# A change to a kernel

A Trainium2 kernel in raw Bass for eight cores. Each change is traced through the code before it is run; then its result is given, and at the end why.

## The inputs

From the reference program:

~~~python
kernel_name = 'mk_seq_postln_d1_jaxref_1024_b21275'
def setup_inputs(seed: int = 0):
    np.random.seed(seed)
    _w = jnp.asarray
    def _L0_attn_setup():
        import jax, jax.numpy as jnp
        import numpy as np
        B, S, D, K = (4, 4096, 1024, 64)
        key = jax.random.key(seed)
        kx, kq, kk, kv, ko = jax.random.split(key, 5)
        scale = 1.0 / np.sqrt(D)
        return {'x': jax.random.normal(kx, (B, S, D), dtype=jnp.float32), 'Wq': jax.random.uniform(kq, (K, D), dtype=jnp.float32, minval=-scale, maxval=scale), 'Wk': jax.random.uniform(kk, (K, D), dtype=jnp.float32, minval=-scale, maxval=scale), 'Wv': jax.random.uniform(kv, (K, D), dtype=jnp.float32, minval=-scale, maxval=scale), 'Wo': jax.random.uniform(ko, (D, K), dtype=jnp.float32, minval=-1.0 / np.sqrt(K), maxval=1.0 / np.sqrt(K))}
    _L0_attn_in = _L0_attn_setup()
    def _L0_ffn_setup():
        import jax, jax.numpy as jnp
        import numpy as np
        B, S, H, E, K, F = (4, 2048, 1024, 8, 512, 4096)
        key = jax.random.key(seed)
        k0, k1, k2, k3 = jax.random.split(key, 4)
        sc = lambda d: 1.0 / np.sqrt(d).astype(np.float32)
        return {'x': jax.random.normal(k0, (B, S, H), jnp.float32), 'Wg': jax.random.normal(k1, (E, H), jnp.float32) * sc(H), 'W1': jax.random.normal(k2, (E, H, F), jnp.float32) * sc(H), 'b1': jnp.zeros((E, F), jnp.float32), 'W2': jax.random.normal(k3, (E, F, H), jnp.float32) * sc(F), 'b2': jnp.zeros((E, H), jnp.float32)}
    _L0_ffn_in = _L0_ffn_setup()
    _d = {
        "L0_attn_x": _L0_attn_in["x"],
        "L0_attn_Wq": _L0_attn_in["Wq"],
        "L0_attn_Wk": _L0_attn_in["Wk"],
        "L0_attn_Wv": _L0_attn_in["Wv"],
        "L0_attn_Wo": _L0_attn_in["Wo"],
        "L0_ffn_Wg": _L0_ffn_in["Wg"],
        "L0_ffn_W1": _L0_ffn_in["W1"],
        "L0_ffn_b1": _L0_ffn_in["b1"],
        "L0_ffn_W2": _L0_ffn_in["W2"],
        "L0_ffn_b2": _L0_ffn_in["b2"],
    }
    _x0 = _d["L0_attn_x"]
    _d["L0_attn_x"] = jax.random.normal(jax.random.fold_in(jax.random.key(seed), 1), (8, 2048, 1024), dtype=_x0.dtype)
    del _x0
    return _d
~~~

## The kernel

This version passes the check below. Parts that the changes do not touch are left out, as marked.

~~~python
import numpy as np
import ml_dtypes
import concourse.bass as bass
import concourse.mybir as mybir
from concourse.bass_utils import run_bass_kernel_spmd
from contextlib import ExitStack
F32 = mybir.dt.float32
BF16 = mybir.dt.bfloat16
I32 = mybir.dt.int32
AF = mybir.ActivationFunctionType
ALU = mybir.AluOpType
IOA = bass.IndirectOffsetOnAxis
AX = mybir.AxisListType.X
S = 2048
D = 1024
HT = 8
E = 8
F = 4096
FT = 32
QD = 64
KSEL = 512
NCH = S // 128
NG = 4
NS = KSEL // 128
EPS = 1e-5
ROUNDS = 10
RING = 14
NPC = 16
T_FFN = FT + 2 * (3 + NS)
V_FFN = 2 * NS
S_ORDER = [[0, 1, 2, 3], [2, 3, 0, 1]]
AM_OFF = [0, 512, 896, 1152]
EARLY = 6
def piece_done(gi):
    e, k = divmod(gi, NPC)
    if k < 8:
        return e * T_FFN + 4 * (k + 1)
    hh, q = divmod(k - 8, 4)
    base = e * T_FFN + FT + hh * (3 + NS)
    return base + (q + 1 if q < 3 else 3 + NS)
def out_done(e, hh, i):
    return e * T_FFN + FT + hh * (3 + NS) + 3 + i + 1
def build_program():
    nc = bass.Bass("TRN2", target_bir_lowering=False)
    def din(name, shape, dt=F32):
        return nc.dram_tensor(name, shape, dt, kind="ExternalInput").ap()
# ... lines 47 to 55 left out
    b2_d = din("b2", [E, D])
# ... lines 57 to 59 left out
    out_d = nc.dram_tensor("out", [S, D], F32, kind="ExternalOutput").ap()
    x1acc = nc.dram_tensor("x1acc", [S, D], F32, kind="Internal").ap()
    x1bf = nc.dram_tensor("x1bf", [S, D], BF16, kind="Internal").ap()
    with ExitStack() as st_:
        def sb(name, shape, dt=F32):
            return st_.enter_context(nc.sbuf_tensor(name, shape, dt))
        def sem(name):
            return st_.enter_context(nc.semaphore(name))
        big0 = sb("big0", [128, FT * 512], BF16)
        ring = sb("ring", [128, RING, 4096], BF16)
        exT2 = [sb(f"exT{i}", [128, HT * KSEL], BF16) for i in range(2)]
        exg = sb("exg", [128, NS, D], BF16)
        outsb = sb("outsb", [128, NS, D], F32)
        pick_a = sb("pick_a", [128, NCH, 128], BF16)
        def h1T(k_):
            return big0[:, k_ * KSEL:(k_ + 1) * KSEL]
        slot = [ring[:, i, :].rearrange("p (j f) -> p j f", j=HT) for i in range(RING)]
        xTf = [big0[:, 8192 * i:8192 * (i + 1)].bitcast(F32).rearrange(
            "p (k t) -> p k t", k=HT) for i in range(2)]
        xTb = [exT2[i][:].rearrange("p (k t) -> p k t", k=HT) for i in range(2)]
        def two_slots(i):
            return ring[:, i:i + 2, :].rearrange("p s f -> p (s f)").bitcast(F32)
        xn = [outsb[:]] + [two_slots(i).rearrange("p (c d) -> p c d", d=D)
                           for i in (8, 10, 12)]
        x2 = ring[:, 2:10, :].rearrange("p s f -> p (s f)").bitcast(F32).rearrange(
            "p (c d) -> p c d", d=D)
        xsel = [t.bitcast(F32).rearrange("p (c d) -> p c d", d=D)
                for t in (exg[:].rearrange("p s d -> p (s d)"), exT2[0][:])]
        pre_f = two_slots(6)
        wkvq_f = pre_f[:, 0:1536]
        woT_f = pre_f[0:QD, 1536:2560]
        woN_f = pre_f[:, 2560:3072].rearrange("p (k m) -> p k m", k=HT)
        part = [pre_f[:, 3072 + 128 * i:3200 + 128 * i] for i in range(2)]
        pre_b = exg[:].rearrange("p s d -> p (s d)")
# ... lines 94 to 117 left out
        ones_b = sb("ones_b", [1, 128], BF16)
# ... lines 119 to 150 left out
        slot_a = sb("slot_a", [128, NCH, E], BF16)
        slot_b = sb("slot_b", [128, NCH, E], BF16)
        pick_b = sb("pick_b", [128, NCH, NS], BF16)
        pay = sb("pay", [128, NCH, NS, 5], BF16)
        dg = sb("dg", [128, NS, 5])
        gsum = sb("gsum", [128, NS])
        G2 = [sb(f"G{i}", [128, NS]) for i in range(2)]
        idx2 = [sb(f"idx{i}", [128, NS], I32) for i in range(2)]
        b1f = sb("b1f", [128, E, FT])
        b2bf2 = [sb(f"b2bf{i}", [1, D], BF16) for i in range(2)]
        cb = sb("cb_s", [128, 1060], BF16)
        cf = sb("cf_s", [128, 128])
        cns = sb("cns", [128, 2])
        step_s = sb("step_s", [128, ROUNDS, 8], I32)
        identb = cb[:, 0:128]
        cmask = cb[:, 128:640]
        same = cb[:, 640:768]
        before = cb[:, 768:896]
        ids_sb = cb[:, 896:928].rearrange("p (c t) -> p c t", t=2)
        iota_s = cb[:, 928:1060]
        identf = cf[:]
        C_EPS = cns[:, 0:1]
        C_NEG = cns[0:QD, 1:2]
# ... lines 174 to 184 left out
        bank = [st_.enter_context(nc.psum_tensor(f"bank{i}", [128, 512], F32))
# ... lines 186 to 197 left out
        PS4 = [bank[2], bank[3], bank[0], bank[1]]
# ... lines 199 to 205 left out
        s_xn = [sem(f"s_xn{g}") for g in range(NG)]
# ... lines 207 to 219 left out
        s_q = sem("s_q")
        s_gx = sem("s_gx")
# ... lines 222 to 235 left out
        s_lgx = sem("s_lgx")
        s_del = sem("s_del")
        s_x1p = sem("s_x1p")
        s_sq = sem("s_sq")
        s_var = sem("s_var")
        s_ln = sem("s_ln")
        s_rstd = sem("s_rstd")
        s_nmr = sem("s_nmr")
        s_lgm = sem("s_lgm")
        s_esm = sem("s_esm")
        s_sm = sem("s_sm")
        s_norm = sem("s_norm")
        s_x1b = sem("s_x1b")
        s_x1st = sem("s_x1st")
        s_probT = sem("s_probT")
        s_cnt = sem("s_cnt")
        s_sum = sem("s_sum")
        s_tot = sem("s_tot")
        s_base = sem("s_base")
        s_slot = sem("s_slot")
        s_slotT = sem("s_slotT")
        s_pick = sem("s_pick")
        s_disp = sem("s_disp")
        s_idx = sem("s_idx")
        s_gat = sem("s_gat")
        s_ext = sem("s_ext")
        s_exe = sem("s_exe")
        s_wld = [sem(f"s_wld{i}") for i in range(RING)]
        s_b2p = [sem("s_b2a"), sem("s_b2b")]
        s_tffn = sem("s_tffn")
        s_vffn = sem("s_vffn")
        s_affn = sem("s_affn")
        s_gsc = sem("s_gsc")
        s_x2ld = [sem(f"s_x2ld{i}") for i in range(NCH)]
        s_var2 = sem("s_var2")
        s_ln2 = sem("s_ln2")
        s_rstd2 = sem("s_rstd2")
        s_shift2 = sem("s_shift2")
        s_norm2 = sem("s_norm2")
        s_ost = sem("s_ost")
        s_xsel = sem("s_xsel")
        s_fvar = sem("s_fvar")
        s_fln = sem("s_fln")
# ... lines 279 to 283 left out
        block = st_.enter_context(nc.Block())
        @block.sync
        def _(sync):
            def load_xT(g):
                if g >= 2:
                    sync.wait_ge(s_gx, g - 1)
                sync.dma_start(out=xTf[g % 2].rearrange("p k t -> p (k t)"),
                               in_=xT_d[g]).then_inc(s_xT[g], 16)
            def load_xn(g):
                sync.dma_start(
                    out=xn[g],
                    in_=x_d[512 * g:512 * (g + 1), :].rearrange("(c p) d -> p c d", p=128),
                ).then_inc(s_xn[g], 16)
            sync.dma_start(out=wg_f.rearrange("p k e -> p (k e)"),
                           in_=wg_d).then_inc(s_wg, 16)
            sync.dma_start(out=wkvq_f, in_=wkvq_d).then_inc(s_wkvq, 16)
            for h, s_half in ((0, s_xT[0]), (1, s_xTh)):
                sync.dma_start(
                    out=xTf[0][:, 4 * h:4 * h + 4, :].rearrange("p k t -> p (k t)"),
                    in_=xT_d[0, :, 2048 * h:2048 * (h + 1)]).then_inc(s_half, 16)
            sync.dma_start(out=cb[:], in_=cb_d).then_inc(s_cst, 16)
            sync.dma_start(out=woN_f.rearrange("p k m -> p (k m)"),
                           in_=woN_d).then_inc(s_woN, 16)
            load_xT(1)
            sync.dma_start(out=woT_f, in_=woT_d).then_inc(s_woT, 16)
            sync.dma_start(out=cf[:], in_=cf_d).then_inc(s_cst, 16)
            load_xn(0)
            load_xT(2)
            load_xn(1)
            load_xT(3)
            load_xn(2)
            load_xn(3)
            for g in range(NG):
                sync.wait_ge(s_norm, 4 * (g + 1))
                sync.dma_start(
                    out=x1acc[512 * g:512 * (g + 1), :].rearrange("(c p) d -> p c d", p=128),
                    in_=xn[g]).then_inc(s_x1st, 16)
            sync.wait_ge(s_gsc, 16 * NS * (E - 1))
            for c in range(NCH):
                if c % 2 == 0:
                    sync.wait_ge(s_tffn, piece_done((E - 1) * NPC + 2 + c // 2))
                sync.dma_start(out=x2[:, c, :],
                               in_=x1acc[128 * c:128 * (c + 1), :]).then_inc(s_x2ld[c], 16)
            for c in range(NCH):
                sync.wait_ge(s_norm2, c + 1)
                sync.dma_start(out=out_d[128 * c:128 * (c + 1), :],
                               in_=x2[:, c, :]).then_inc(s_ost, 16)
            sync.wait_ge(s_ost, 16 * NCH)
        @block.gpsimd
        def _(gpsimd):
            def wload(gi):
                e, k = divmod(gi, NPC)
                if gi >= RING:
                    gpsimd.wait_ge(s_tffn, piece_done(gi - RING))
                src = w1_d[e, k] if k < 8 else w2_d[e, (k - 8) // 4, (k - 8) % 4]
                gpsimd.dma_start(out=ring[:, gi % RING, :],
                                 in_=src).then_inc(s_wld[gi % RING], 16)
            def gathers(e):
                gpsimd.wait_ge(s_idx, e + 1)
                if e > 0:
                    gpsimd.wait_ge(s_ext, NS * e)
                for sN in range(NS):
                    gpsimd.indirect_dma_start(
                        exg[:, sN, :], None,
                        x1bf, IOA(idx2[e % 2][:, sN:sN + 1], 0),
                    ).then_inc(s_gat, 16)
            def b2load(e):
                if e >= 2:
                    gpsimd.wait_ge(s_tffn, out_done(e - 2, 1, NS - 1))
                gpsimd.dma_start(out=b2bf2[e % 2][:],
                                 in_=b2_d[e:e + 1, :]).then_inc(s_b2p[e % 2], 16)
            def scatter_adds(e):
                if e > 0:
                    gpsimd.wait_ge(s_gsc, 16 * NS * e)
                gpsimd.wait_ge(s_vffn, e * V_FFN + V_FFN)
                for sN in range(NS):
                    gpsimd.indirect_dma_start(
                        x1acc, IOA(idx2[e % 2][:, sN:sN + 1], 0),
                        outsb[:, sN, :], None,
                        compute_op=ALU.add,
                    ).then_inc(s_gsc, 16)
            gpsimd.wait_ge(s_woT, 16)
            gpsimd.tensor_copy(woT_b, woT_f).then_inc(s_woTb, 1)
            b2load(0)
            b2load(1)
            def cast_hi(g):
                gpsimd.wait_ge(s_xT[g], 16)
                gpsimd.wait_ge(s_xTc, g)
                if g >= 2:
                    gpsimd.wait_ge(s_q, g - 1)
                gpsimd.tensor_copy(xTb[g % 2][:, 4:8, :],
                                   xTf[g % 2][:, 4:8, :]).then_inc(s_xTc, 1)
            def norm(g):
                gpsimd.wait_ge(s_nmr, g + 1)
                for c in range(4 * g, 4 * g + 4):
                    gpsimd.tensor_scalar(xn[g][:, c % 4, :], xn[g][:, c % 4, :],
                                         rstd1[:, c:c + 1], nmr1[:, c:c + 1],
                                         ALU.mult, ALU.add).then_inc(s_norm, 1)
                gpsimd.wait_ge(s_norm, 4 * (g + 1))
                gpsimd.dma_start(
                    out=x1bf[512 * g:512 * (g + 1), :].rearrange("(c p) d -> p c d", p=128),
                    in_=xn[g]).then_inc(s_x1b, 16)
            cast_hi(1)
            cast_hi(2)
            norm(0)
            cast_hi(3)
            norm(1)
            gpsimd.wait_ge(s_xn[3], 16)
            wload(0)
            wload(1)
            norm(2)
            wload(2)
            wload(3)
            norm(3)
            wload(4)
            wload(5)
            gpsimd.wait_ge(s_x1b, 16 * NG)
            gathers(0)
            wload(6)
            wload(7)
            gpsimd.wait_ge(s_x1st, 16 * NG)
            for gi in range(8, RING):
                wload(gi)
            for gi in range(RING, E * NPC):
                e, k = divmod(gi - RING, NPC)
                wload(gi)
                if k == 0 and e > 0:
                    scatter_adds(e - 1)
                if k == 3 and e + 1 < E:
                    gathers(e + 1)
                if k == 12 and e + 2 < E:
                    b2load(e + 2)
            gpsimd.wait_ge(s_ext, NS * E)
            gpsimd.wait_ge(s_gsc, 16 * NS * (E - 1))
            for sN in range(NS):
                gpsimd.indirect_dma_start(
                    xsel[sN // 2][:, sN % 2, :], None,
                    x1acc, IOA(idx2[(E - 1) % 2][:, sN:sN + 1], 0),
                ).then_inc(s_xsel, 16)
            gpsimd.wait_ge(s_ost, 16 * NCH)
            for i in range(NS):
                sN = S_ORDER[1][i]
                gpsimd.wait_ge(s_fnorm, i + 1)
                gpsimd.indirect_dma_start(
                    out_d, IOA(idx2[(E - 1) % 2][:, sN:sN + 1], 0),
                    outsb[:, sN, :], None,
                ).then_inc(s_fout, 16)
            gpsimd.wait_ge(s_fout, 16 * NS)
        @block.tensor
        def _(tensor):
            def mm_kv(g, lo, hi):
                for kt in range(lo, hi):
                    mm = tensor.matmul(bank[0][:], wkvq_b[:, kt, 0:128], xTb[g % 2][:, kt, :],
                                       start=False, stop=(kt == HT - 1))
                return mm
            def mm_q(g, lo, hi):
                for kt in range(lo, hi):
                    mm = tensor.matmul(bank[1][0:QD, :], wkvq_b[:, kt, 128:192],
                                       xTb[g % 2][:, kt, :],
                                       start=False, stop=(kt == HT - 1))
                return mm
            def bias_kv():
                tensor.matmul(bank[0][:], kbias[:], one_row[:], start=True, stop=False)
            def bias_q():
                tensor.matmul(bank[1][0:QD, :], ones_b[0:1, 0:QD], one_row[:],
                              start=True, stop=False)
            def t_kv(g):
                tensor.wait_ge(s_feat, 2 * g - 1)
                tensor.wait_ge(s_vb, g)
                if g >= 2:
                    tensor.wait_ge(s_x1p, 4 * (g - 2) + 1)
                bias_kv()
                tensor.wait_ge(s_xTb, g + 1)
                mm_kv(g, 0, 4)
                tensor.wait_ge(s_xTc, g + 1)
                mm_kv(g, 4, HT).then_inc(s_kv, 1)
            def t_q(g):
                tensor.wait_ge(s_feat, 2 * g)
                bias_q()
                mm_q(g, 0, HT).then_inc(s_q, 1)
            def t_gate(g):
                if g > 0:
                    tensor.wait_ge(s_part, g)
                    tensor.wait_ge(s_amb, 4 * g)
                for kt in range(HT):
                    for c in range(4):
                        mm = tensor.matmul(gx_ps[32 * c:32 * (c + 1), :], wg_c[:, kt, :],
                                           xTf[g % 2][:, kt, 128 * c:128 * (c + 1)],
                                           start=(kt == 0), stop=(kt == HT - 1))
                mm.then_inc(s_gx, 1)
            def t_am(g):
                tensor.wait_ge(s_feat, 2 * g + 2)
# ... lines 476 to 479 left out
                for c in range(4):
                    mm = tensor.transpose(kvt_ps[:, 128 * c:128 * (c + 1)],
                                          KVb[:, 128 * c:128 * (c + 1)], identb)
                mm.then_inc(s_kvt, 1)
                for j in range(4):
                    mm = tensor.matmul(am_ps[j], KVb[0:QD, 128 * j:128 * (j + 1)],
                                       Qb[g % 2][:, 128 * j:512],
                                       start=True, stop=True)
                mm.then_inc(s_am, 1)
            def t_num(g):
                if g > 0:
# ... lines 491 to 496 left out
                for j in range(4):
                    n = 128 * (4 - j)
                    mm = tensor.matmul(bank[5][0:QD + 1, 128 * j:512], kvt[:, j, 64:129],
                                       amb[:, AM_OFF[j]:AM_OFF[j] + n],
                                       start=(g == 0 and j == 0), stop=(j == 3))
                mm.then_inc(s_num, 1)
                for c in range(4):
                    mm = tensor.matmul(st_ps, kvt[:, c, 0:QD],
                                       kvt[:, c, 64:129], start=(c == 0), stop=(c == 3))
                mm.then_inc(s_st, 1)
            def t_gd(g):
                if g + 1 < NG:
                    tensor.wait_ge(s_feat, 2 * g + 4)
                tensor.wait_ge(s_part, g + 1)
                tensor.transpose(xt_ps, part[g % 2], identf)
                tensor.wait_ge(s_numf, g + 1)
                for c in range(4):
                    mm = tensor.matmul(gd_ps[:, c, :], num_f[:, 128 * c:128 * (c + 1)], gw_e[:],
                                       start=True, stop=True)
                mm.then_inc(s_gd, 1)
            def t_delta(g, c, b):
                tensor.matmul(bank[b][:], num_b[:, 128 * c:128 * (c + 1)],
                              woT_b[:, 0:512], start=True, stop=True)
                tensor.matmul(bank[b + 1][:], num_b[:, 128 * c:128 * (c + 1)],
                              woT_b[:, 512:1024], start=True, stop=True).then_inc(s_del, 1)
            tensor.wait_ge(s_init, 1)
            tensor.wait_ge(s_wgs, 1)
            tensor.matmul(wm_ps, mean_w, wg_s[:], start=True, stop=True).then_inc(s_wgm, 1)
            tensor.wait_ge(s_wb, 1)
            bias_kv()
# ... lines 527 to 531 left out
            mm_kv(0, 4, HT).then_inc(s_kv, 1)
            mm_q(0, 4, HT).then_inc(s_q, 1)
            tensor.wait_ge(s_wgc, 1)
            t_gate(0)
            tensor.wait_ge(s_woN, 16)
            for kt in range(HT):
                mm = tensor.matmul(gw_ps, woN_f[:, kt, :], wg_c[:, kt, 0:E],
                                   start=(kt == 0), stop=(kt == HT - 1))
            mm.then_inc(s_gw, 1)
            tensor.wait_ge(s_cst, 32)
            t_am(0)
# ... lines 543 to 572 left out
            for r in range(ROUNDS):
                tensor.wait_ge(s_cnt, r + 1)
                tensor.matmul(bank[3][:, 0:8], same, cnt[:],
                              start=True, stop=True).then_inc(s_sum, 1)
            tensor.wait_ge(s_tot, 1)
            tensor.matmul(bank[3][:, 0:2], before, tot[:], start=True, stop=True)
            tensor.matmul(bank[3][:, 2:4], same, tot[:],
                          start=True, stop=True).then_inc(s_base, 1)
            tensor.wait_ge(s_slot, 1)
            tensor.transpose(bank[2][:, 0:128], slot_t, identf).then_inc(s_slotT, 1)
            def t_dispatch(e):
                tensor.wait_ge(s_pick, e + 1)
                for c in range(NCH):
                    mm = tensor.matmul(ps_gd, pick_a[:, c, :],
                                       pay[:, c, :, :].rearrange("p s v -> p (s v)"),
                                       start=(c == 0), stop=(c == NCH - 1))
                mm.then_inc(s_disp, 1)
            def t_exT(e, sN):
                if sN == 0:
                    tensor.wait_ge(s_gat, 16 * NS * (e + 1))
                if NS * e + sN >= 2:
                    tensor.wait_ge(s_exe, NS * e + sN - 1)
                for kt in range(HT):
                    mm = tensor.transpose(ps_ex[sN % 2][:, 128 * kt:128 * (kt + 1)],
                                          exg[:, sN, 128 * kt:128 * (kt + 1)], identb)
                mm.then_inc(s_ext, 1)
            t_dispatch(0)
            for sN in range(NS):
                t_exT(0, sN)
            for e in range(E):
                AB = e * FT
                VB = e * V_FFN
                tensor.wait_ge(s_exe, NS * (e + 1))
                for g8 in range(8):
                    if g8 == 2 and e + 1 < E:
                        t_dispatch(e + 1)
                    gi = e * NPC + g8
                    tensor.wait_ge(s_wld[gi % RING], 16 * (gi // RING + 1))
                    for jj in range(4):
                        kk = g8 * 4 + jj
                        if AB + kk - 1 > 0:
                            tensor.wait_ge(s_affn, AB + kk - 1)
                        if kk < 2 and e > 0:
                            tensor.wait_ge(s_vffn, VB - 4 + kk + 1)
                        for kt in range(HT):
                            mm = tensor.matmul(bank[kk % 2][:],
                                               slot[gi % RING][:, kt, 128 * jj:128 * (jj + 1)],
                                               exT2[e % 2][:, kt * KSEL:(kt + 1) * KSEL],
                                               start=(kt == 0), stop=(kt == HT - 1))
                        mm.then_inc(s_tffn, 1)
                tensor.wait_ge(s_b2p[e % 2], 16 * (e // 2 + 1))
                if e > 0:
                    tensor.wait_ge(s_vffn, VB)
                for hh in range(2):
                    for q in range(4):
                        gi = e * NPC + 8 + 4 * hh + q
                        tensor.wait_ge(s_wld[gi % RING], 16 * (gi // RING + 1))
                        if hh == 0:
                            tensor.wait_ge(s_affn, AB + 8 * (q + 1))
                        for i in range(NS):
                            sN = S_ORDER[hh][i] if q == 3 else i
                            if hh == 0 and q == 0 and sN == 2:
                                tensor.wait_ge(s_affn, AB + FT)
                            if hh == 1 and q == 0:
                                tensor.wait_ge(s_vffn, VB + sN + 1)
                            for f in range(8):
                                mm = tensor.matmul(PS4[sN][:],
                                                   h1T(8 * q + f)[:, 128 * sN:128 * (sN + 1)],
                                                   slot[gi % RING][:, f, :],
                                                   start=(q == 0 and f == 0), stop=False)
                            if q == 3:
                                mm = tensor.matmul(PS4[sN][:], ones_b[:],
                                                   b2bf2[e % 2][0:1, 512 * hh:512 * (hh + 1)],
                                                   start=False, stop=True)
                                mm.then_inc(s_tffn, 1)
                        if q < 3:
                            mm.then_inc(s_tffn, 1)
                        if hh == 1 and e + 1 < E:
                            t_exT(e + 1, q)
        @block.vector
        def _(vector):
            vcnt = [0]
            def vg(ins):
                ins.then_inc(s_vself, 1)
                vcnt[0] += 1
                vector.wait_ge(s_vself, vcnt[0])
            def cast_lo(g):
                vector.wait_ge(s_xT[g], 16)
                if g >= 2:
                    vector.wait_ge(s_q, g - 1)
                vector.tensor_copy(xTb[g % 2][:, 0:4, :],
                                   xTf[g % 2][:, 0:4, :]).then_inc(s_xTb, 1)
            def feats(g):
                vector.wait_ge(s_exp, 2 * g + 1)
                if g > 0:
                    vector.wait_ge(s_am, g)
                vector.scalar_tensor_tensor(KVb[0:QD, :], exp_k, 1.0, bank[0][0:QD, :],
                                            ALU.min, ALU.max).then_inc(s_feat, 1)
                vector.wait_ge(s_exp, 2 * g + 2)
                vector.scalar_tensor_tensor(Qb[g % 2], exp_q, 1.0, bank[1][0:QD, :],
                                            ALU.min, ALU.max).then_inc(s_feat, 1)
            def stats_a(g):
                cs = slice(4 * g, 4 * g + 4)
                vg(vector.tensor_tensor(mean1[:, cs], sums[:, cs, 0], sums[:, cs, 1], ALU.add))
                vg(vector.tensor_scalar_mul(mean1[:, cs], mean1[:, cs], 1.0 / D))
                vg(vector.tensor_tensor(msq1[:, cs], mean1[:, cs], mean1[:, cs], ALU.mult))
                vector.wait_ge(s_sq, 4 * g + 4)
                vector.scalar_tensor_tensor(var1[:, cs], ssq[:, cs], 1.0 / D, msq1[:, cs],
                                            ALU.mult, ALU.subtract).then_inc(s_var, 1)
            def stats_b(g):
                cs = slice(4 * g, 4 * g + 4)
                vector.wait_ge(s_rstd, g + 1)
                vector.scalar_tensor_tensor(nmr1[:, cs], mean1[:, cs], -1.0, rstd1[:, cs],
                                            ALU.mult, ALU.mult).then_inc(s_nmr, 1)
                vg(vector.tensor_tensor(
                    lg[:, cs, :], lgx[:, cs, :],
# ... lines 689 to 694 left out
            def stats_c(g):
                cs = slice(4 * g, 4 * g + 4)
                vector.wait_ge(s_esm, g + 1)
                vg(vector.reduce_sum(esum[:, cs].unsqueeze(2), e_sb[:, cs, :], AX))
                vg(vector.reciprocal(erec[:, cs], esum[:, cs]))
                vector.tensor_tensor(
                    sm_sb[:, cs, :], e_sb[:, cs, :],
                    erec[:, cs].unsqueeze(2).broadcast_to((128, 4, E)),
                    ALU.mult).then_inc(s_sm, 1)
            vector.memset(one_row[:], 1.0)
            vector.memset(ones_b[:], 1.0)
# ... lines 706 to 717 left out
            def masks(g):
                vector.wait_ge(s_am, g + 1)
                for j in range(4):
                    n = 128 * (4 - j)
                    vector.tensor_tensor(amb[:, AM_OFF[j]:AM_OFF[j] + n],
                                         am_ps[j], cmask[:, 0:n],
                                         ALU.mult).then_inc(s_amb, 1)
            def x_plus_attn(g, c, b):
                cc = 4 * g + c
                vector.wait_ge(s_del, cc + 1)
                vector.scalar_tensor_tensor(
                    xn[g][:, c, 0:512], bank[b][:], rden[:, cc:cc + 1],
                    xn[g][:, c, 0:512], ALU.mult, ALU.add,
                    accum_out=sums[:, cc, 0:1])
                vector.scalar_tensor_tensor(
                    xn[g][:, c, 512:1024], bank[b + 1][:], rden[:, cc:cc + 1],
                    xn[g][:, c, 512:1024], ALU.mult, ALU.add,
                    accum_out=sums[:, cc, 1:2]).then_inc(s_x1p, 1)
# ... lines 736 to 754 left out
            for g in range(NG):
# ... lines 756 to 774 left out
                vector.tensor_tensor(lgx[:, cs, :], gdr[:, cs, :], xg_ps,
                                     ALU.add).then_inc(s_lgx, 1)
                if g + 2 < NG:
                    cast_lo(g + 2)
                vector.wait_ge(s_xn[g], 16)
                x_plus_attn(g, 0, 0)
                x_plus_attn(g, 1, 5)
# ... lines 782 to 830 left out
            vector.scalar_tensor_tensor(slot_t, gt, 4096.0, eq,
                                        ALU.add, ALU.add).then_inc(s_slot, 1)
            vg(vector.tensor_copy(gsplit[:, :, :, 1], gres))
            vg(vector.tensor_tensor(gsplit[:, :, :, 2], gres, gsplit[:, :, :, 1],
# ... lines 835 to 843 left out
            def picks(e):
                if e > 0:
                    vector.wait_ge(s_disp, e)
                vector.tensor_tensor(
                    pick_a[:],
                    slot_a[:, :, e].unsqueeze(2).broadcast_to((128, NCH, 128)),
                    iota_s[:, 0:128].unsqueeze(1).broadcast_to((128, NCH, 128)),
                    ALU.is_equal)
                vg(vector.tensor_tensor(
                    pick_b[:],
                    slot_b[:, :, e].unsqueeze(2).broadcast_to((128, NCH, NS)),
                    iota_s[:, 128:128 + NS].unsqueeze(1).broadcast_to((128, NCH, NS)),
                    ALU.is_equal))
                vector.tensor_tensor(
                    pay[:, :, :, 0:2],
                    pick_b[:].unsqueeze(3).broadcast_to((128, NCH, NS, 2)),
                    ids_sb.unsqueeze(2).broadcast_to((128, NCH, NS, 2)),
                    ALU.mult)
                vector.tensor_tensor(
                    pay[:, :, :, 2:5],
                    pick_b[:].unsqueeze(3).broadcast_to((128, NCH, NS, 3)),
                    gsplit[:, :, e, :].unsqueeze(2).broadcast_to((128, NCH, NS, 3)),
                    ALU.mult).then_inc(s_pick, 1)
            def slots_of(e):
                if e >= 2:
                    vector.wait_ge(s_gsc, 16 * NS * (e - 1))
                vector.wait_ge(s_disp, e + 1)
                vg(vector.tensor_copy(dg[:].rearrange("p s v -> p (s v)"), ps_gd))
                vector.scalar_tensor_tensor(idx2[e % 2][:], dg[:, :, 1], 128.0,
                                            dg[:, :, 0], ALU.mult,
                                            ALU.add).then_inc(s_idx, 1)
                vg(vector.tensor_tensor(gsum[:], dg[:, :, 2], dg[:, :, 3], ALU.add))
                vg(vector.tensor_tensor(G2[e % 2][:], gsum[:], dg[:, :, 4], ALU.add))
            picks(0)
            slots_of(0)
            for e in range(E - 1):
                picks(e + 1)
                slots_of(e + 1)
                for hh in range(2):
                    for i in range(NS):
                        sN = S_ORDER[hh][i]
                        if hh == 0 and i == 0 and e > 0:
                            vector.wait_ge(s_gsc, 16 * NS * e)
                        vector.wait_ge(s_tffn, out_done(e, hh, i))
                        vector.tensor_scalar(outsb[:, sN, 512 * hh:512 * (hh + 1)],
                                             PS4[sN][:], G2[e % 2][:, sN:sN + 1],
                                             None, ALU.mult).then_inc(s_vffn, 1)
            def stats2(c):
                vector.wait_ge(s_x2ld[c], 16)
                vector.bn_stats(half_st[:, c, 0:6], x2[:, c, 0:512])
                vg(vector.bn_stats(half_st[:, c, 6:12], x2[:, c, 512:1024]))
                vector.bn_aggr(mv[:, c, :], half_st[:, c, :]).then_inc(s_var2, 1)
            def shift_of(c):
                vector.wait_ge(s_rstd2, c + 1)
                vector.scalar_tensor_tensor(shift2[:, c:c + 1], mv[:, c, 0:1], -1.0,
                                            rstd2[:, c:c + 1], ALU.mult,
                                            ALU.mult).then_inc(s_shift2, 1)
            def last_half(hh, i):
                e = E - 1
                sN = S_ORDER[hh][i]
                hs = slice(512 * hh, 512 * (hh + 1))
                vector.wait_ge(s_tffn, out_done(e, hh, i))
                vector.scalar_tensor_tensor(outsb[:, sN, hs], PS4[sN][:],
                                            G2[e % 2][:, sN:sN + 1],
                                            xsel[sN // 2][:, sN % 2, hs],
                                            ALU.mult, ALU.add).then_inc(s_vffn, 1)
                vector.wait_ge(s_vffn, e * V_FFN + NS * hh + i + 1)
                vg(vector.bn_stats(fin_st[:, sN, 6 * hh:6 * hh + 6], outsb[:, sN, hs]))
            EARLY_CH = 12
            stats2(0)
            for c in range(EARLY_CH):
                stats2(c + 1)
                shift_of(c)
            vector.wait_ge(s_xsel, 16 * NS)
            for i in range(NS):
                last_half(0, i)
            for c in range(EARLY_CH, NCH):
                if c + 1 < NCH:
                    stats2(c + 1)
                shift_of(c)
            def fin_var(i):
                sN = S_ORDER[1][i]
                last_half(1, i)
                vector.bn_aggr(fin_mv[:, sN, :], fin_st[:, sN, :]).then_inc(s_fvar, 1)
            fin_var(0)
            for i in range(NS):
                sN = S_ORDER[1][i]
                if i + 1 < NS:
                    fin_var(i + 1)
                vector.wait_ge(s_frstd, i + 1)
                vector.scalar_tensor_tensor(fin_shift[:, sN:sN + 1], fin_mv[:, sN, 0:1], -1.0,
                                            fin_rstd[:, sN:sN + 1], ALU.mult,
                                            ALU.mult).then_inc(s_fshift, 1)
        @block.scalar
        def _(scalar):
# ... lines 939 to 942 left out
            def exp_kv(g):
                scalar.wait_ge(s_kv, g + 1)
                if g > 0:
                    scalar.wait_ge(s_feat, 2 * g)
                scalar.activation(exp_k, bank[0][0:QD, :], AF.Exp,
                                  bias=C_NEG).then_inc(s_exp, 1)
                if g > 0:
                    scalar.wait_ge(s_am, g)
                scalar.activation(KVb[QD:128, :], bank[0][QD:128, :],
                                  AF.Copy).then_inc(s_vb, 1)
            def exp_of_q(g):
                scalar.wait_ge(s_q, g + 1)
                scalar.activation(exp_q, bank[1][0:QD, :], AF.Exp,
                                  bias=C_NEG).then_inc(s_exp, 1)
            def parts(g):
                scalar.wait_ge(s_gx, g + 1)
                if g >= 2:
                    scalar.wait_ge(s_gd, g - 1)
                scalar.activation(part[g % 2], gx_ps, AF.Copy).then_inc(s_part, 1)
            def squares(g, c):
                cc = 4 * g + c
                scalar.wait_ge(s_x1p, cc + 1)
                if cc > 0:
                    scalar.wait_ge(s_sq, cc)
                scalar.activation(sq_scr[:], xn[g][:, c, :], AF.Square,
                                  accum_out=ssq[:, cc:cc + 1]).then_inc(s_sq, 1)
            def rstd_of_x1(g):
                cs = slice(4 * g, 4 * g + 4)
                scalar.wait_ge(s_var, g + 1)
                scalar.activation(ln1[:, cs], var1[:, cs], AF.Ln,
                                  bias=C_EPS).then_inc(s_ln, 1)
                scalar.wait_ge(s_ln, g + 1)
                scalar.activation(rstd1[:, cs], ln1[:, cs], AF.Exp,
                                  scale=-0.5).then_inc(s_rstd, 1)
            def e_soft(g):
                cs = slice(4 * g, 4 * g + 4)
                scalar.wait_ge(s_lgm, g + 1)
                scalar.activation(e_sb[:, cs, :], lg[:, cs, :], AF.Exp).then_inc(s_esm, 1)
# ... lines 981 to 1017 left out
            def a_exT(e):
                for sN in range(NS):
                    scalar.wait_ge(s_ext, NS * e + sN + 1)
                    scalar.activation(
                        exT2[e % 2][:].rearrange("p (k s) -> p k s", k=HT)[
                            :, :, 128 * sN:128 * (sN + 1)],
                        ps_ex[sN % 2].rearrange("p (k s) -> p k s", k=HT),
                        AF.Copy).then_inc(s_exe, 1)
            a_exT(0)
            scalar.wait_ge(s_b1, 16)
            for e in range(E):
                for kk in range(FT):
                    scalar.wait_ge(s_tffn, e * T_FFN + kk + 1)
                    scalar.activation(h1T(kk), bank[kk % 2][:], AF.Gelu_apprx_tanh,
                                      bias=b1f[:, e, kk:kk + 1]).then_inc(s_affn, 1)
                if e + 1 < E:
                    a_exT(e + 1)
            def rstd_of(c):
                scalar.wait_ge(s_var2, c + 1)
                scalar.activation(lnv[:, c:c + 1], mv[:, c, 1:2], AF.Ln,
                                  bias=C_EPS).then_inc(s_ln2, 1)
                scalar.wait_ge(s_ln2, c + 1)
                scalar.activation(rstd2[:, c:c + 1], lnv[:, c:c + 1], AF.Exp,
                                  scale=-0.5).then_inc(s_rstd2, 1)
# ... lines 1042 to 1049 left out
            def fin_rstd_of(i):
                sN = S_ORDER[1][i]
                scalar.wait_ge(s_fvar, i + 1)
                scalar.activation(fin_ln[:, sN:sN + 1], fin_mv[:, sN, 1:2], AF.Ln,
                                  bias=C_EPS).then_inc(s_fln, 1)
                scalar.wait_ge(s_fln, i + 1)
                scalar.activation(fin_rstd[:, sN:sN + 1], fin_ln[:, sN:sN + 1], AF.Exp,
                                  scale=-0.5).then_inc(s_frstd, 1)
# ... lines 1058 to 1065 left out
def _consts():
# ... lines 1067 to 1071 left out
    before = same & (i[:, None] // E < i[None, :] // E)
    t = i[:, None] + 128 * np.arange(NCH)[None, :]
    ids = np.stack([t % 128, t // 128], axis=-1).reshape(128, NCH * 2)
    iota = np.tile(np.concatenate([i, np.arange(NS)])[None, :], (128, 1))
# ... lines 1076 to 1078 left out
    step = np.tile(step.reshape(1, 8 * ROUNDS), (128, 1)).astype(np.int32)
    return dict(cb=cb, cf=cf, step=step)
def _rows_by_tile(w):
    n, m = w.shape
    return np.ascontiguousarray(
        w.reshape(n // 128, 128, m).transpose(1, 0, 2)).reshape(128, -1)
def _w1_tiles(w1):
    w = np.asarray(w1).reshape(E, 8, 128, 8, 512)
    return np.ascontiguousarray(w.transpose(0, 3, 2, 1, 4)).reshape(E, 8, 128, 4096)
def _w2_tiles(w2):
    w = np.asarray(w2).reshape(E, 4, 8, 128, 2, 512)
    return np.ascontiguousarray(w.transpose(0, 4, 1, 3, 2, 5)).reshape(E, 2, 4, 128, 4096)
def kernel(L0_attn_x, L0_attn_Wq, L0_attn_Wk, L0_attn_Wv, L0_attn_Wo,
           L0_ffn_Wg, L0_ffn_W1, L0_ffn_b1, L0_ffn_W2, L0_ffn_b2):
    x = np.asarray(L0_attn_x)
    B = x.shape[0]
# ... lines 1095 to 1118 left out
~~~

## The check

Each version is built for the chip and then run in the instruction-level simulator with its race detector on. The run must end, and the outputs must be finite and agree with the reference within bounds. A version can fail by a data race, a semaphore race, a deadlock, NaN or inf, wrong values, a read of memory that it has not written, or a refusal by the build. The simulator fills memory that was never written with NaN and refuses most reads of bytes that still belong to an earlier tile.

## Change 1, to the kernel above

~~~diff
--- before.py
+++ after.py
@@ -81,6 +81,8 @@
             return ring[:, i:i + 2, :].rearrange("p s f -> p (s f)").bitcast(F32)
         xn = [outsb[:]] + [two_slots(i).rearrange("p (c d) -> p c d", d=D)
                            for i in (8, 10, 12)]
+        x1b = [t.rearrange("p (c d) -> p c d", d=D)
+               for t in (big0[:, 0:4096], big0[:, 4096:8192], exT2[0][:], exT2[1][:])]
         x2 = ring[:, 2:10, :].rearrange("p s f -> p (s f)").bitcast(F32).rearrange(
             "p (c d) -> p c d", d=D)
         xsel = [t.bitcast(F32).rearrange("p (c d) -> p c d", d=D)
@@ -157,7 +159,8 @@
         G2 = [sb(f"G{i}", [128, NS]) for i in range(2)]
         idx2 = [sb(f"idx{i}", [128, NS], I32) for i in range(2)]
         b1f = sb("b1f", [128, E, FT])
-        b2bf2 = [sb(f"b2bf{i}", [1, D], BF16) for i in range(2)]
+        b2bf = sb("b2bf", [1, D], BF16)
+        b2bc = sb("b2bc", [128, D], BF16)
         cb = sb("cb_s", [128, 1060], BF16)
         cf = sb("cf_s", [128, 128])
         cns = sb("cns", [128, 2])
@@ -246,6 +249,7 @@
         s_sm = sem("s_sm")
         s_norm = sem("s_norm")
         s_x1b = sem("s_x1b")
+        s_nb = sem("s_nb")
         s_x1st = sem("s_x1st")
         s_probT = sem("s_probT")
         s_cnt = sem("s_cnt")
@@ -261,7 +265,10 @@
         s_ext = sem("s_ext")
         s_exe = sem("s_exe")
         s_wld = [sem(f"s_wld{i}") for i in range(RING)]
-        s_b2p = [sem("s_b2a"), sem("s_b2b")]
+        s_b2p = sem("s_b2p")
+        s_b2m = sem("s_b2m")
+        s_b2c = sem("s_b2c")
+        s_b2v = sem("s_b2v")
         s_tffn = sem("s_tffn")
         s_vffn = sem("s_vffn")
         s_affn = sem("s_affn")
@@ -318,6 +325,10 @@
                 sync.dma_start(
                     out=x1acc[512 * g:512 * (g + 1), :].rearrange("(c p) d -> p c d", p=128),
                     in_=xn[g]).then_inc(s_x1st, 16)
+                sync.wait_ge(s_nb, 4 * (g + 1))
+                sync.dma_start(
+                    out=x1bf[512 * g:512 * (g + 1), :].rearrange("(c p) d -> p c d", p=128),
+                    in_=x1b[g]).then_inc(s_x1b, 16)
             sync.wait_ge(s_gsc, 16 * NS * (E - 1))
             for c in range(NCH):
                 if c % 2 == 0:
@@ -348,10 +359,9 @@
                         x1bf, IOA(idx2[e % 2][:, sN:sN + 1], 0),
                     ).then_inc(s_gat, 16)
             def b2load(e):
-                if e >= 2:
-                    gpsimd.wait_ge(s_tffn, out_done(e - 2, 1, NS - 1))
-                gpsimd.dma_start(out=b2bf2[e % 2][:],
-                                 in_=b2_d[e:e + 1, :]).then_inc(s_b2p[e % 2], 16)
+                if e > 0:
+                    gpsimd.wait_ge(s_b2m, 2 * e)
+                gpsimd.dma_start(out=b2bf[:], in_=b2_d[e:e + 1, :]).then_inc(s_b2p, 16)
             def scatter_adds(e):
                 if e > 0:
                     gpsimd.wait_ge(s_gsc, 16 * NS * e)
@@ -365,7 +375,6 @@
             gpsimd.wait_ge(s_woT, 16)
             gpsimd.tensor_copy(woT_b, woT_f).then_inc(s_woTb, 1)
             b2load(0)
-            b2load(1)
             def cast_hi(g):
                 gpsimd.wait_ge(s_xT[g], 16)
                 gpsimd.wait_ge(s_xTc, g)
@@ -379,30 +388,35 @@
                     gpsimd.tensor_scalar(xn[g][:, c % 4, :], xn[g][:, c % 4, :],
                                          rstd1[:, c:c + 1], nmr1[:, c:c + 1],
                                          ALU.mult, ALU.add).then_inc(s_norm, 1)
+                if g < 2:
+                    gpsimd.wait_ge(s_gx, 3)
+                else:
+                    gpsimd.wait_ge(s_q, g + 1)
                 gpsimd.wait_ge(s_norm, 4 * (g + 1))
-                gpsimd.dma_start(
-                    out=x1bf[512 * g:512 * (g + 1), :].rearrange("(c p) d -> p c d", p=128),
-                    in_=xn[g]).then_inc(s_x1b, 16)
+                for c in range(4):
+                    gpsimd.tensor_copy(x1b[g][:, c, :], xn[g][:, c, :]).then_inc(s_nb, 1)
             cast_hi(1)
             cast_hi(2)
+            cast_hi(3)
+            gpsimd.wait_ge(s_xn[3], 16)
+            for gi in range(4):
+                wload(gi)
             norm(0)
-            cast_hi(3)
             norm(1)
-            gpsimd.wait_ge(s_xn[3], 16)
-            wload(0)
-            wload(1)
             norm(2)
-            wload(2)
-            wload(3)
-            norm(3)
+            gpsimd.wait_ge(s_del, 4 * NG)
             wload(4)
             wload(5)
+            gpsimd.wait_ge(s_x1st, 32)
+            wload(8)
+            wload(9)
+            norm(3)
             gpsimd.wait_ge(s_x1b, 16 * NG)
             gathers(0)
             wload(6)
             wload(7)
             gpsimd.wait_ge(s_x1st, 16 * NG)
-            for gi in range(8, RING):
+            for gi in range(10, RING):
                 wload(gi)
             for gi in range(RING, E * NPC):
                 e, k = divmod(gi - RING, NPC)
@@ -411,8 +425,8 @@
                     scatter_adds(e - 1)
                 if k == 3 and e + 1 < E:
                     gathers(e + 1)
-                if k == 12 and e + 2 < E:
-                    b2load(e + 2)
+                if k == 8 and e + 1 < E:
+                    b2load(e + 1)
             gpsimd.wait_ge(s_ext, NS * E)
             gpsimd.wait_ge(s_gsc, 16 * NS * (E - 1))
             for sN in range(NS):
@@ -596,6 +610,27 @@
                     mm = tensor.transpose(ps_ex[sN % 2][:, 128 * kt:128 * (kt + 1)],
                                           exg[:, sN, 128 * kt:128 * (kt + 1)], identb)
                 mm.then_inc(s_ext, 1)
+            def t_b2(e, hh):
+                tensor.wait_ge(s_b2p, 16 * (e + 1))
+                if 2 * e + hh > 0:
+                    tensor.wait_ge(s_b2c, 2 * e + hh)
+                tensor.matmul(bank[7][:], ones_b[:], b2bf[0:1, 512 * hh:512 * (hh + 1)],
+                              start=True, stop=True).then_inc(s_b2m, 1)
+            def t_last_half():
+                e = E - 1
+                for i in range(NS):
+                    sN = S_ORDER[1][i]
+                    tensor.wait_ge(s_vffn, e * V_FFN + sN + 1)
+                    for q in range(4):
+                        gi = e * NPC + 12 + q
+                        tensor.wait_ge(s_wld[gi % RING], 16 * (gi // RING + 1))
+                        for f in range(8):
+                            mm = tensor.matmul(PS4[sN][:],
+                                               h1T(8 * q + f)[:, 128 * sN:128 * (sN + 1)],
+                                               slot[gi % RING][:, f, :],
+                                               start=(q == 0 and f == 0),
+                                               stop=(q == 3 and f == 7))
+                    mm.then_inc(s_tffn, 4 if i == 0 else 1)
             t_dispatch(0)
             for sN in range(NS):
                 t_exT(0, sN)
@@ -606,6 +641,8 @@
                 for g8 in range(8):
                     if g8 == 2 and e + 1 < E:
                         t_dispatch(e + 1)
+                    if g8 == 3 or g8 == 5:
+                        t_b2(e, (g8 - 3) // 2)
                     gi = e * NPC + g8
                     tensor.wait_ge(s_wld[gi % RING], 16 * (gi // RING + 1))
                     for jj in range(4):
@@ -620,10 +657,12 @@
                                                exT2[e % 2][:, kt * KSEL:(kt + 1) * KSEL],
                                                start=(kt == 0), stop=(kt == HT - 1))
                         mm.then_inc(s_tffn, 1)
-                tensor.wait_ge(s_b2p[e % 2], 16 * (e // 2 + 1))
                 if e > 0:
                     tensor.wait_ge(s_vffn, VB)
                 for hh in range(2):
+                    if e == E - 1 and hh == 1:
+                        t_last_half()
+                        continue
                     for q in range(4):
                         gi = e * NPC + 8 + 4 * hh + q
                         tensor.wait_ge(s_wld[gi % RING], 16 * (gi // RING + 1))
@@ -639,16 +678,16 @@
                                 mm = tensor.matmul(PS4[sN][:],
                                                    h1T(8 * q + f)[:, 128 * sN:128 * (sN + 1)],
                                                    slot[gi % RING][:, f, :],
-                                                   start=(q == 0 and f == 0), stop=False)
+                                                   start=(q == 0 and f == 0),
+                                                   stop=(q == 3 and f == 7))
                             if q == 3:
-                                mm = tensor.matmul(PS4[sN][:], ones_b[:],
-                                                   b2bf2[e % 2][0:1, 512 * hh:512 * (hh + 1)],
-                                                   start=False, stop=True)
                                 mm.then_inc(s_tffn, 1)
                         if q < 3:
                             mm.then_inc(s_tffn, 1)
-                        if hh == 1 and e + 1 < E:
-                            t_exT(e + 1, q)
+                        if e + 1 < E and hh == 0 and q == 3:
+                            t_exT(e + 1, 0)
+                        if e + 1 < E and hh == 1 and q < 3:
+                            t_exT(e + 1, q + 1)
         @block.vector
         def _(vector):
             vcnt = [0]
@@ -874,20 +913,36 @@
                                             ALU.add).then_inc(s_idx, 1)
                 vg(vector.tensor_tensor(gsum[:], dg[:, :, 2], dg[:, :, 3], ALU.add))
                 vg(vector.tensor_tensor(G2[e % 2][:], gsum[:], dg[:, :, 4], ALU.add))
+            def b2_copy(e):
+                for hh in range(2):
+                    hs = slice(512 * hh, 512 * (hh + 1))
+                    vector.wait_ge(s_b2m, 2 * e + hh + 1)
+                    vector.tensor_copy(b2bc[:, hs], bank[7][:]).then_inc(s_b2c, 1)
+            def b2_fill(e):
+                vector.wait_ge(s_b2c, 2 * e + 2)
+                for sN in range(NS):
+                    vector.tensor_scalar(outsb[:, sN, :], b2bc[:], G2[e % 2][:, sN:sN + 1],
+                                         None, ALU.mult).then_inc(s_b2v, 1)
             picks(0)
             slots_of(0)
             for e in range(E - 1):
                 picks(e + 1)
+                b2_copy(e)
                 slots_of(e + 1)
+                if e > 0:
+                    vector.wait_ge(s_gsc, 16 * NS * e)
+                else:
+                    vector.wait_ge(s_x1st, 16 * NG)
+                b2_fill(e)
+                vector.wait_ge(s_b2v, NS * (e + 1))
                 for hh in range(2):
                     for i in range(NS):
                         sN = S_ORDER[hh][i]
-                        if hh == 0 and i == 0 and e > 0:
-                            vector.wait_ge(s_gsc, 16 * NS * e)
+                        hs = slice(512 * hh, 512 * (hh + 1))
                         vector.wait_ge(s_tffn, out_done(e, hh, i))
-                        vector.tensor_scalar(outsb[:, sN, 512 * hh:512 * (hh + 1)],
-                                             PS4[sN][:], G2[e % 2][:, sN:sN + 1],
-                                             None, ALU.mult).then_inc(s_vffn, 1)
+                        vector.scalar_tensor_tensor(outsb[:, sN, hs], PS4[sN][:],
+                                                    G2[e % 2][:, sN:sN + 1], outsb[:, sN, hs],
+                                                    ALU.mult, ALU.add).then_inc(s_vffn, 1)
             def stats2(c):
                 vector.wait_ge(s_x2ld[c], 16)
                 vector.bn_stats(half_st[:, c, 0:6], x2[:, c, 0:512])
@@ -909,12 +964,19 @@
                                             ALU.mult, ALU.add).then_inc(s_vffn, 1)
                 vector.wait_ge(s_vffn, e * V_FFN + NS * hh + i + 1)
                 vg(vector.bn_stats(fin_st[:, sN, 6 * hh:6 * hh + 6], outsb[:, sN, hs]))
-            EARLY_CH = 12
+            EARLY_CH = 8
+            b2_copy(E - 1)
+            vector.wait_ge(s_xsel, 16 * NS)
+            vector.wait_ge(s_b2c, 2 * E)
+            for sN in range(NS):
+                xs = xsel[sN // 2][:, sN % 2, :]
+                vector.scalar_tensor_tensor(xs, b2bc[:], G2[(E - 1) % 2][:, sN:sN + 1], xs,
+                                            ALU.mult, ALU.add).then_inc(s_b2v, 1)
             stats2(0)
             for c in range(EARLY_CH):
                 stats2(c + 1)
                 shift_of(c)
-            vector.wait_ge(s_xsel, 16 * NS)
+            vector.wait_ge(s_b2v, NS * E)
             for i in range(NS):
                 last_half(0, i)
             for c in range(EARLY_CH, NCH):
~~~

### Trace

1. The hunks in order.
 - `x1b`: bf16 views of `big0[:, 0:4096]`, `big0[:, 4096:8192]`, `exT2[0]`, `exT2[1]`.
 - `b2bf2` becomes `b2bf` plus `b2bc`.
 - Semaphores: `s_nb`, `s_b2m`, `s_b2c`, `s_b2v` are new; `s_b2p` is now single.
 - Sync: the x1bf store moves here, after `s_nb`.
 - Gpsimd: `b2load` waits on `s_b2m`; `norm` copies to `x1b`; norms and wloads are reordered, with new waits `s_del` 16 and `s_x1st` 32; `b2load` moves to k == 8.
 - Tensor: `t_b2` into bank 7, `t_last_half`, bias matmuls removed, `t_exT` moved.
 - Vector: `b2_copy`, `b2_fill`, accumulating evacuation, xsel pre-add, `EARLY_CH` 8.

2. Space. Two [1, 1024] bf16 rows took 4096 bytes per partition. `b2bf` 2048 plus `b2bc` 2048 is also 4096, so SBUF does not grow. Semaphores rise by three.

3. `x1b` bytes. `xTf[0]` is `big0[:, 0:8192]`, so `x1b[0]` and `x1b[1]` cover the input tile of g = 0 and 2. Can a copy land while that is still read? `norm` waits `s_gx` 3, the end of `t_gate(2)`, the last printed reader; `cast_hi(2)` is earlier on the same queue, and its bytes feed `t_kv(2)` through `s_xTc`. `x1b[2]` is `xTb[0]`, guarded by `s_q` 3; `x1b[3]` is `xTb[1]`, guarded by `s_q` 4. Later writers of these bytes (`a_exT`, gelu into `h1T`) follow `gathers(0)`, which follows `s_x1b` 64, the full total of four stores. The cast reads `xn[g]` after `s_norm` 4(g+1). That guards these bytes at both ends.

4. `b2_fill(0)` overwrites `outsb`, which is `xn[0]`. Vector waits `s_x1st` 64, all four stores. The gpsimd copy out of `xn[0]` also has to be finished: sync waited `s_nb` 12 before issuing the fourth x1acc store, so the same 64 covers it.

5. The b2 loop. For e = 0, load gives `s_b2p` 16; `t_b2(0,0)` raises `s_b2m` to 1, vector copies and raises `s_b2c` to 1, `t_b2(0,1)` waits 1, then both reach 2. `b2load(1)` waits `s_b2m` 2, so `b2bf` is not overwritten early. At e = 3 the values are `s_b2p` 64, `s_b2c` 6 and 7, `s_b2m` 8. At e = 7, `b2load(7)` sits at gi = 14 + 6·16 + 8 = 118, inside the loop; `s_b2c` ends at 16. `b2bc` is rewritten only after `s_b2v` NS(e+1). Bank 7's other tenants lie in the left-out lines 186 to 197, so aliasing there is not judged.

6. Does the e loop lock? Gpsimd stops at `gathers(e+1)` (k = 3) for `s_idx`, which now follows `b2_copy(e)`, which needs tensor at g8 == 5. By then wload has issued up to piece 16e+17, so expert e has all its pieces. `t_exT(e+1,0)` at hh 0, q 3 waits that gather and the `s_exe` from the previous expert. `s_disp`, `s_pick` and `scatter_adds(e-1)` depend only on earlier stages. No cycle appears.

7. Counts of the last half. Expert 7's base before hh 1 is 7·46 + 32 + 7 = 361. The first group adds 4, giving 365 = `out_done(7,1,0)`; the others give 366, 367, 368. No printed x2 load waits on a q piece of that half: its largest index is k = 9. Each group waits `e * V_FFN + sN + 1`, the matching hh 0 evacuation. `start` and `stop` enclose all 32 matmuls.

8. Final vector part. `xsel` needs `s_ext` 32 and `s_gsc` 448, both available before last-half work. The pre-add raises `s_b2v` from 28 to 32 = NS·E, awaited before `last_half(0, ...)`. The operands are SBUF, full 128 partitions, with a [128,1] scalar. `stats2(8)` needs a chunk released at k = 6, no cycle.

9. New gpsimd order. `cast_hi(3)` precedes all norms, and nothing printed in attention waits for a norm. wload 0 to 3 touch slots 0 to 3 and 4, 5 come after all deltas; residents of those slots are partly in left-out lines. Then:
 `gpsimd.wait_ge(s_x1st, 32)`
 `wload(8)`, `wload(9)`.
 Slots 8 and 9 are `xn[1]`, the source of x1acc store 1.

10. Does `s_x1st` 32 prove that stores 0 and 1 ended? The increments are four DMAs of 16 on one semaphore. Sync issues store 2 on `s_norm` 12. Gpsimd runs `norm(2)` before this wait, so `s_norm` reaches 12 beforehand and store 2 may already be in flight. Sync never waits on `s_x1st`; between stores 1 and 2 it waits only `s_norm` and `s_nb` 8, and the latter shows gpsimd copies, not DMA ends. The Trainium skill (DMA: Bandwidth & Descriptors) says that a DMA counts 16 engine completions, that completion is not FIFO per issuing engine, and that two DMAs in flight on one semaphore can fill one another's count. So 32 can be 16 from store 0 plus a mixture from stores 1 and 2.

11. Is some other line holding store 2 back until store 1 is done? `s_x1b` is a separate semaphore, awaited in full only after `norm(3)`. `s_del` 16 is tensor progress. The only other printed waits on `s_x1st` are for 64, where every increment is needed. Store 3 is safely later, as `norm(3)` follows the wait; store 2 is not. A consequence is also possible: wload(8) overwriting `xn[1]` while store 1 reads it.

12. Weighing. The DMA semaphore at step 10 allows different increments to meet the wait, with the overwrite of slots 8 and 9 behind it as a data race. The wait itself comes first, in the attention tail, ahead of every expert change. The other paths close, apart from hidden bank and slot aliases. The forecast is a failure as a semaphore race on `s_x1st`; a pass would require same-queue stores to be taken as ordered, for which there is no support.

Verdict before the run: it fails with a semaphore race (chance of passing: 27 in 100).

### Result

The version failed with a semaphore race.

~~~text
SemaphoreRace: Pool (I-194) waits for semaphore $157 s_x1st >= 32, which can be met by SP (I-64) (incremented it to 16), SP (I-68) (incremented it to 32) and also by SP (I-68) (incremented it to 32), SP (I-72) (incremented it to 48): on hardware the wait may pass after either.
~~~

## Trying a fix

Step 10 found it: Pool I-194 is `gpsimd.wait_ge(s_x1st, 32)`, and SP I-64, I-68, I-72 are x1acc stores 0, 1, 2. Store 2 must follow the counted 32, so sync waits. `s_nb` 12 also states that the casts left `xn[1]`.

~~~diff
--- before.py
+++ after.py
@@ -323,4 +323,6 @@
             for g in range(NG):
                 sync.wait_ge(s_norm, 4 * (g + 1))
+                if g == 2:
+                    sync.wait_ge(s_x1st, 32)
                 sync.dma_start(
                     out=x1acc[512 * g:512 * (g + 1), :].rearrange("(c p) d -> p c d", p=128),
@@ -408,4 +410,5 @@
             wload(4)
             wload(5)
+            gpsimd.wait_ge(s_nb, 12)
             gpsimd.wait_ge(s_x1st, 32)
             wload(8)
~~~

Only stores 0 and 1 can supply the 32 that sync awaits, and stores 2 and 3 then follow those increments, so the Pool wait has one meaning. Totals stay at 64. Both stores are already issued, and `norm(0)` to `norm(2)` have already issued all twelve copies, so neither new wait can lock. The remaining risk is a fault hidden behind this one: residents of ring slots 0 to 5, or tenants of bank 7, in left-out lines. Chance of passing: 80 in 100.

The patched version passed the check.

The run confirms that the patch cures the fault in the simulator; the patched version was not run on a chip. It adds more order than needed: "Store 2 must follow the counted 32" is too strong, since a semaphore of its own for store 1 would serve. Stores 0 and 1 no longer overlap store 2. `s_nb` 12 includes casts of `xn[2]`, and was not tested alone. The forecast's risk rested on left-out lines.

## Why change 1 failed

The rule is on the Trainium skill's page DMA: Bandwidth & Descriptors: two DMAs in flight on one semaphore can fill each other's count, so a partial total names no particular store. Before the change, `wload(8)` and `wload(9)` followed a wait for the full 64. On a chip, the early wait could pass too soon and `wload(8)` overwrite `xn[1]` while its store still reads it.

The trace in hindsight. The forecast was right, for the real cause. Steps 10 and 11 decided it and hold: store 2 can be in flight before the wait, and neither `s_nb` 8, `s_x1b` nor `s_del` orders it behind the earlier stores. The message's second pair is stores 1 and 2, without store 0, where step 10 gave mixtures that include store 0. Recounted: `out_done(7,1,0)` is 322 + 32 + 7 + 3 + 1 = 365, and `b2load(7)` at gi 118 is right.

Bank 7's other tenants (step 5) and the residents of slots 0 to 5 (step 9) rested on left-out lines; the patched version keeps both arrangements and passed the simulator. The overwrite of `xn[1]` during its store, named in step 11, is closed there too, because a count of 32 can now come only after stores 0 and 1 have landed.

To carry over. When a change adds a wait for part of a DMA semaphore's total, check whether a later DMA on that semaphore can be issued before the awaited one has landed. If it can, a partial total does not identify which finished: hold the later DMA back until the counted ones have landed, wait for the full total, or give each DMA its own semaphore.
